# A change to a kernel

A Trainium2 kernel in Tile. Each change is traced through the code before it is run; then its result is given, and at the end why.

## The inputs

From the reference program:

~~~python
kernel_name = 'mk_adj_resnorm_d2_adj_512_9d5adf'
~~~

The reference program's inputs, by name, type and shape:

~~~text
x: float32 [4096, 512]
adj: int32 [4096, 4096]
L0_gnn_W_nb: float32 [512, 512]
L0_gnn_b_nb: float32 [512]
L0_gnn_W_line: float32 [512, 512]
L0_gnn_b_line: float32 [512]
L1_gnn_W: float32 [512, 512]
L1_gnn_bW: float32 [512]
L1_gnn_a1: float32 [512]
L1_gnn_b1: float32 []
L1_gnn_a2: float32 [512]
L1_gnn_b2: float32 []
~~~

## The kernel

This version passes the check below.

~~~python
from contextlib import ExitStack
import concourse.bass as bass
import concourse.tile as tile
from concourse import mybir
from concourse.bass import ds, ts
from concourse.masks import make_identity
from concourse._compat import with_exitstack
F32 = mybir.dt.float32
F32R = mybir.dt.float32r
BF16 = mybir.dt.bfloat16
U8 = mybir.dt.uint8
I32 = mybir.dt.int32
AF = mybir.ActivationFunctionType
ALU = mybir.AluOpType
AX = mybir.AxisListType
PSUM = bass.MemoryType.PSUM
DRAM = bass.MemoryType.DRAM
P = 128
NEIGHBORS = 64.0
EPS = 1e-5
NEG = -9000000000000000.0
STEEP = 2000.0
def interleave(n_steps, ahead, produce, consume):
    for s in range(n_steps + ahead):
        if s < n_steps:
            produce(s)
        if s >= ahead:
            consume(s - ahead)
@with_exitstack
def two_layer_adj_gnn(
    ctx: ExitStack,
    tc: tile.TileContext,
    x: bass.AP,
    adj: bass.AP,
    w_nb: bass.AP,
    b_nb: bass.AP,
    w_line: bass.AP,
    b_line: bass.AP,
    w: bass.AP,
    b_w: bass.AP,
    a1: bass.AP,
    b1: bass.AP,
    a2: bass.AP,
    b2: bass.AP,
    out: bass.AP,
):
    nc = tc.nc
    N, C = x.shape
    NB = N // P
    NC = C // P
    GB = 4
    NG = NB // GB
    CH = 2048
    NCH = N // CH
    x_blk = x.rearrange("(n p) c -> p n c", p=P)
    adj_blk = adj.rearrange("(n p) j -> n p j", p=P)
    out_blk = out.rearrange("(n p) c -> n p c", p=P)
    const = ctx.enter_context(tc.tile_pool(name="const", bufs=1))
    dram = ctx.enter_context(tc.tile_pool(name="dram", bufs=1, space=DRAM))
    stat = ctx.enter_context(tc.tile_pool(name="stat", bufs=4))
    ident = const.tile([P, P], F32, name="ident")
    make_identity(nc, ident)
    ident_h = const.tile([P, P], BF16, name="ident_h")
    nc.vector.tensor_copy(ident_h, ident)
    ones = const.tile([P, 1], F32, name="ones")
    nc.vector.memset(ones, 1.0)
    neg = const.tile([P, 1], F32, name="neg")
    nc.vector.memset(neg, NEG)
    steep = const.tile([P, 2], F32, name="steep")
    nc.vector.memset(steep[:, 0:1], -STEEP / 2)
    nc.vector.memset(steep[:, 1:2], STEEP / 2)
    neg_half = const.tile([P, 1], F32, name="neg_half")
    nc.vector.memset(neg_half, -0.5)
    x1_d = [dram.tile([P, C], F32, name=f"x1_d{i}") for i in range(NB)]
    own_d = [dram.tile([P, C], F32, name=f"own_d{i}") for i in range(NB)]
    keep_d = [dram.tile([P, N], BF16, name=f"keep_d{i}") for i in range(NB)]
    no_edge_d = [dram.tile([P, N], U8, name=f"no_edge_d{i}") for i in range(NB)]
    def transpose_to(dst, psum_pool, src_of, n, identity, dt):
        pt = psum_pool.tile([P, n, P], dt, name="pt")
        for k in range(n):
            nc.tensor.transpose(pt[:, k, :], src_of(k), identity)
        nc.scalar.copy(dst, pt)
    def layernorm(dst, y):
        st = stat.tile([P, nc.vector.BN_STATS_DIM], F32, name="st")
        nc.vector.bn_stats(st, y)
        mv = stat.tile([P, nc.vector.BN_AGGR_DIM], F32, name="mv")
        nc.vector.bn_aggr(mv, st)
        ve = stat.tile([P, 1], F32, name="ve")
        nc.vector.tensor_scalar_add(ve, mv[:, 1:2], EPS)
        rs = stat.tile([P, 1], F32, name="rs")
        nc.gpsimd.tensor_tensor(rs, ve, neg_half, ALU.pow)
        nc.vector.tensor_scalar(dst, y, mv[:, 0:1], rs, ALU.subtract, ALU.mult)
    with ExitStack() as l0:
        big = l0.enter_context(tc.tile_pool(name="l0_big", bufs=1))
        adj_p = l0.enter_context(tc.tile_pool(name="l0_adj", bufs=2))
        left_p = l0.enter_context(tc.tile_pool(name="l0_left", bufs=1))
        y_hi = big.tile([P, NB, C], F32R, name="y_hi")
        y_lo = big.tile([P, NB, C], F32R, name="y_lo")
        bias_nb = big.tile([P, C], F32, name="bias_nb")
        rcnt = big.tile([P, NB], F32, name="rcnt")
        some = big.tile([P, NB], F32, name="some")
        loaded = {}
        ends = {}
        def load_adj(s):
            i, h = divmod(s, NCH)
            a = adj_p.tile([P, CH], I32, name="a")
            nc.sync.dma_start(a, adj_blk[i][:, ts(h, CH)])
            loaded[s] = a
        def edges(s):
            i, h = divmod(s, NCH)
            if s == 0:
                load_adj(0)
            if s + 1 < NB * NCH:
                load_adj(s + 1)
            a = loaded.pop(s)
            edge = adj_p.tile([P, CH], BF16, name="edge")
            nc.scalar.activation(edge, a, AF.Sigmoid, bias=steep[:, 0:1], scale=STEEP)
            ne = adj_p.tile([P, CH], U8, name="ne")
            nc.scalar.activation(ne, a, AF.Sigmoid, bias=steep[:, 1:2], scale=-STEEP)
            nc.gpsimd.dma_start(no_edge_d[i][:, ts(h, CH)], ne)
            left = left_p.tile([P, CH], BF16, name="left")
            nc.vector.tensor_tensor_scan(
                left,
                ones.to_broadcast([P, CH]),
                edge,
                NEIGHBORS + 1.0 if h == 0 else ends[i],
                ALU.max,
                ALU.subtract,
            )
            end = stat.tile([P, 1], F32, name="end")
            nc.vector.tensor_copy(end, left[:, CH - 1 : CH])
            ends[i] = end
            keep = adj_p.tile([P, CH], BF16, name="keep")
            nc.vector.tensor_tensor(keep, edge, left, ALU.min)
            nc.gpsimd.dma_start(keep_d[i][:, ts(h, CH)], keep)
            if h == NCH - 1:
                cnt = stat.tile([P, 1], F32, name="cnt")
                nc.vector.tensor_scalar(cnt, end, 1.0, -1.0, ALU.max, ALU.mult)
                nc.vector.tensor_scalar_add(cnt, cnt, NEIGHBORS + 1.0)
                nc.vector.tensor_scalar(some[:, i : i + 1], cnt, 0.0, None, ALU.is_gt)
                nc.vector.tensor_scalar_max(cnt, cnt, 1.0)
                nc.vector.reciprocal(rcnt[:, i : i + 1], cnt)
        done = [0]
        def edges_until(s):
            while done[0] < min(s, NB * NCH):
                edges(done[0])
                done[0] += 1
        with ExitStack() as la:
            wp = la.enter_context(tc.tile_pool(name="l0_w", bufs=1))
            work = la.enter_context(tc.tile_pool(name="l0_work", bufs=2))
            ps_x = la.enter_context(tc.tile_pool(name="l0_ps_x", bufs=2, space=PSUM))
            ps_lin = la.enter_context(tc.tile_pool(name="l0_ps_lin", bufs=3, space=PSUM))
            bias_line = wp.tile([P, C], F32, name="bias_line")
            w_t = {}
            for name, src in (("nb", w_nb), ("line", w_line)):
                wt = wp.tile([P, NC, C], F32, name=f"wt_{name}")
                for c in range(NC):
                    wn = work.tile([P, C], F32, name="xb")
                    nc.scalar.dma_start(wn, src[ts(c, P), :])
                    transpose_to(
                        wt[:, :, ts(c, P)], ps_x, lambda k, wn=wn: wn[:, ts(k, P)], NC, ident, F32
                    )
                w_t[name] = wt
            nc.sync.dma_start(bias_nb, b_nb.partition_broadcast(P))
            nc.sync.dma_start(bias_line, b_line.partition_broadcast(P))
            def linear(lhs_t, rhs, name):
                pl = ps_lin.tile([P, C], F32, name=name)
                for k in range(NC):
                    nc.tensor.matmul(
                        pl, lhs_t[:, k, :], rhs[:, k, :], start=(k == 0), stop=(k == NC - 1)
                    )
                return pl
            xts = {}
            def load_xt(i):
                xb = work.tile([P, C], F32, name="xb")
                nc.sync.dma_start(xb, x_blk[:, i, :])
                xt = work.tile([P, NC, P], F32, name="xt")
                transpose_to(xt, ps_x, lambda k: xb[:, ts(k, P)], NC, ident, F32)
                xts[i] = xb, xt
            def maps(i):
                edges_until((i + 1) * 3 // 4)
                xb, xt = xts.pop(i)
                y = linear(xt, w_t["nb"], "py")
                nc.scalar.copy(y_hi[:, i, :], y)
                nc.vector.tensor_tensor(
                    y_lo[:, i, :], y, y_hi[:, i, :].bitcast(F32), ALU.subtract
                )
                t = work.tile([P, C], F32, name="t")
                nc.vector.tensor_tensor(
                    t, linear(xt, w_t["line"], "pl"), bias_line, ALU.add
                )
                nc.vector.scalar_tensor_tensor(t, t, 0.01, t, ALU.mult, ALU.max)
                nc.vector.tensor_tensor(t, t, xb, ALU.add)
                nc.gpsimd.dma_start(own_d[i], t)
            interleave(NB, 1, load_xt, maps)
        ktb_p = l0.enter_context(tc.tile_pool(name="l0_ktb", bufs=3))
        kt_p = l0.enter_context(tc.tile_pool(name="l0_kt", bufs=3))
        work = l0.enter_context(tc.tile_pool(name="l0_fin", bufs=2))
        ps_acc = l0.enter_context(tc.tile_pool(name="l0_ps_acc", bufs=3, space=PSUM))
        CB = CH // P
        KB = 8
        NS = NB // KB
        ktbs = {}
        kts = {}
        accs = {}
        def load_kt(s):
            i, h = divmod(s, NCH)
            ktb = ktb_p.tile([P, CB, P], BF16, name="ktb")
            nc.sync.dma_start_transpose(ktb, keep_d[i][:, ts(h, CH)])
            ktbs[s] = ktb
        def produce0(s):
            i, g = divmod(s, NS)
            if g == 0:
                edges_until(NB * 3 // 4 + 2 * (i + 1))
            n, r = divmod(s * KB, CB)
            if r == 0:
                if s == 0:
                    load_kt(0)
                if n + 1 < NB * NCH:
                    load_kt(n + 1)
            kt = kt_p.tile([P, KB, P], F32R, name="kt")
            nc.scalar.copy(kt, ktbs[n][:, ds(r, KB), :])
            kts[s] = kt
        def finish(i):
            y = work.tile([P, C], F32, name="own")
            nc.sync.dma_start(y, own_d[i])
            t = work.tile([P, C], F32, name="t")
            nc.vector.scalar_tensor_tensor(
                t, accs.pop(i), rcnt[:, i : i + 1], bias_nb, ALU.mult, ALU.add
            )
            nc.vector.scalar_tensor_tensor(t, t, 0.01, t, ALU.mult, ALU.max)
            nc.vector.scalar_tensor_tensor(
                y, t, some[:, i : i + 1], y, ALU.mult, ALU.add
            )
            layernorm(y, y)
            nc.gpsimd.dma_start(x1_d[i], y)
        def consume0(s):
            i, g = divmod(s, NS)
            if g == 0:
                accs[i] = ps_acc.tile([P, C], F32, name="acc")
            kt = kts.pop(s)
            for k in range(KB):
                j = g * KB + k
                for term in (y_hi, y_lo):
                    nc.tensor.matmul(
                        accs[i], kt[:, k, :], term[:, j, :],
                        start=(j == 0 and term is y_hi),
                        stop=(j == NB - 1 and term is y_lo),
                    )
            if g == 0 and i > 0:
                finish(i - 1)
        interleave(NB * NS, 2, produce0, consume0)
        finish(NB - 1)
    big = ctx.enter_context(tc.tile_pool(name="l1_big", bufs=1))
    ps_t = ctx.enter_context(tc.tile_pool(name="l1_ps_t", bufs=4, space=PSUM))
    ps_acc = ctx.enter_context(tc.tile_pool(name="l1_ps_acc", bufs=3, space=PSUM))
    wh = big.tile([P, NB, C], F32, name="wh")
    e1 = big.tile([P, NB], F32, name="e1")
    e2 = big.tile([P, NB], F32, name="e2")
    e2_row = big.tile([P, N], F32, name="e2_row")
    with ExitStack() as lw:
        wp = lw.enter_context(tc.tile_pool(name="l1_w", bufs=1))
        work = lw.enter_context(tc.tile_pool(name="l1_wwork", bufs=3))
        ws = wp.tile([P, NC, C], F32, name="ws")
        nc.sync.dma_start(ws, w.rearrange("(k p) c -> p k c", p=P))
        rows = {}
        for name, src, n in (
            ("b_w", b_w, C), ("a1", a1, C), ("a2", a2, C), ("b1", b1, 1), ("b2", b2, 1)
        ):
            rows[name] = wp.tile([P, n], F32, name=f"row_{name}")
            nc.sync.dma_start(rows[name], src.partition_broadcast(P))
        x1_ts = {}
        def produce_w(i):
            x1b = work.tile([P, C], F32, name="x1b")
            nc.sync.dma_start(x1b, x1_d[i])
            x1_ts[i] = work.tile([P, NC, P], F32, name="x1_t")
            transpose_to(x1_ts[i], ps_t, lambda k: x1b[:, ts(k, P)], NC, ident, F32)
        def consume_w(i):
            x1_t = x1_ts.pop(i)
            pw = ps_acc.tile([P, C], F32, name="acc")
            for k in range(NC):
                nc.tensor.matmul(
                    pw, x1_t[:, k, :], ws[:, k, :], start=(k == 0), stop=(k == NC - 1)
                )
            nc.vector.tensor_tensor(wh[:, i, :], pw, rows["b_w"], ALU.add)
            for e, a in ((e1, "a1"), (e2, "a2")):
                prod = work.tile([P, C], F32, name="prod")
                nc.vector.scalar_tensor_tensor(
                    prod, wh[:, i, :], 1.0, rows[a], ALU.mult, ALU.mult,
                    accum_out=e[:, i : i + 1],
                )
        interleave(NB, 2, produce_w, consume_w)
        nc.vector.tensor_scalar_add(e1, e1, rows["b1"])
        nc.vector.tensor_scalar_add(e2, e2, rows["b2"])
        for g in range(NG):
            cols = work.tile([P, GB, P], F32, name="cols")
            nc.vector.tensor_copy(
                cols, e2[:, ts(g, GB)].unsqueeze(2).to_broadcast([P, GB, P])
            )
            transpose_to(
                e2_row[:, ts(g, GB * P)].rearrange("p (k q) -> p k q", k=GB),
                ps_t, lambda k: cols[:, k, :], GB, ident, F32,
            )
    ep = ctx.enter_context(tc.tile_pool(name="l1_e", bufs=2))
    pt_p = ctx.enter_context(tc.tile_pool(name="l1_pt", bufs=4))
    yp = ctx.enter_context(tc.tile_pool(name="l1_y", bufs=2))
    probs = {}
    def attention(i):
        ne = ep.tile([P, N], U8, name="ne1")
        nc.sync.dma_start(ne, no_edge_d[i])
        e = ep.tile([P, N], F32, name="e")
        nc.vector.tensor_scalar(e, e2_row, e1[:, i : i + 1], None, ALU.add)
        nc.vector.scalar_tensor_tensor(e, e, 0.2, e, ALU.mult, ALU.max)
        nc.vector.copy_predicated(e, ne, neg.to_broadcast([P, N]))
        nm = stat.tile([P, 1], F32, name="nm")
        nc.vector.tensor_reduce(nm, e, AX.X, ALU.max, negate=True)
        total = stat.tile([P, 1], F32, name="total")
        nc.scalar.activation(e, e, AF.Exp, bias=nm, accum_out=total)
        nc.vector.reciprocal(total, total)
        probs[i] = e, total
    p_ts = {}
    accs1 = {}
    def produce1(s):
        i, g = divmod(s, NG)
        if g == 0 and i + 1 < NB:
            attention(i + 1)
        e = probs[i][0]
        p_ts[s] = pt_p.tile([P, GB, P], F32, name="p_t")
        transpose_to(
            p_ts[s], ps_t, lambda k: e[:, ts(g * GB + k, P)], GB, ident, F32
        )
    def consume1(s):
        i, g = divmod(s, NG)
        if g == 0:
            accs1[i] = ps_acc.tile([P, C], F32, name="acc")
        p_t = p_ts.pop(s)
        for k in range(GB):
            j = g * GB + k
            nc.tensor.matmul(
                accs1[i], p_t[:, k, :], wh[:, j, :], start=(j == 0), stop=(j == NB - 1)
            )
        if g == NG - 1:
            _, rtotal = probs.pop(i)
            x1b = yp.tile([P, C], F32, name="x1b")
            nc.scalar.dma_start(x1b, x1_d[i])
            y = yp.tile([P, C], F32, name="y")
            nc.vector.scalar_tensor_tensor(
                y, accs1.pop(i), rtotal, x1b, ALU.mult, ALU.add
            )
            layernorm(y, y)
            nc.sync.dma_start(out_blk[i], y)
    attention(0)
    interleave(NB * NG, 2, produce1, consume1)
_INS = [
    "x", "adj",
    "L0_gnn_W_nb", "L0_gnn_b_nb", "L0_gnn_W_line", "L0_gnn_b_line",
    "L1_gnn_W", "L1_gnn_bW", "L1_gnn_a1", "L1_gnn_b1", "L1_gnn_a2", "L1_gnn_b2",
]
_OUTS = [((4096, 512), "float32")]
def kernel(**inputs):
    import numpy as _np
    import concourse.bacc as _bacc
    import concourse.tile as _tile
    from concourse import mybir as _mybir
    from concourse.bass_utils import run_bass_kernel_spmd as _run
    nc = _bacc.Bacc("TRN2", target_bir_lowering=False, num_devices=1)
    arrays, args = {}, []
    for name in _INS:
        a = _np.ascontiguousarray(inputs[name])
        if a.ndim == 0:
            a = a.reshape(1)
        arrays[f"in_{name}_dram"] = a
        args.append(nc.dram_tensor(f"in_{name}_dram", a.shape, _mybir.dt.from_np(a.dtype), kind="ExternalInput").ap())
    for i, (shape, dtype) in enumerate(_OUTS):
        dt = _mybir.dt.from_np(_np.dtype(dtype))
        args.append(nc.dram_tensor(f"out_{i}_dram", shape, dt, kind="ExternalOutput").ap())
    with _tile.TileContext(nc) as tc:
        two_layer_adj_gnn(tc, *args)
    r = _run(nc, [arrays], core_ids=[0])
    got = tuple(r.results[0][f"out_{i}_dram"] for i in range(len(_OUTS)))
    return got[0]
~~~

## The check

Each version is built for the chip and then run in the instruction-level simulator with its race detector on. The run must end, and the outputs must be finite and agree with the reference within bounds. A version can fail by a data race, a semaphore race, a deadlock, NaN or inf, wrong values, a read of memory that it has not written, or a refusal by the build. The simulator fills memory that was never written with NaN and refuses most reads of bytes that still belong to an earlier tile. Tile gives a tile its slot at its first write; tiles of one tag take their slots in the order in which the code first writes them, while other ready work may be reordered; a deadlock over slots is found when the kernel is built. The race detector takes semaphore waits and drains, with what follows from them, as order. Queue order serves between TensorE's matmuls and transposes, except in the row-tile case below; on another engine it does not order a compute instruction's write after an earlier compute instruction's read, whatever the distance. It also counts as data races, when nothing orders them, two engines on one PSUM bank and 32-partition quadrant, reads included; two matmuls from different row tiles of one tiling mode into one bank and quadrant; and two Pool instructions in which different Q7 cores both read or both write the same 16 partitions, the cores being counted from each operand's start partition. A wait on an engine's compute instruction covers its earlier compute instructions. Most reads of SBUF or PSUM bytes last written under another tensor's name are refused, padding included.

## Change 1, to the kernel above

~~~diff
--- before.py
+++ after.py
@@ -18,14 +18,8 @@
 P = 128
 NEIGHBORS = 64.0
 EPS = 1e-5
-NEG = -9000000000000000.0
-STEEP = 2000.0
-def interleave(n_steps, ahead, produce, consume):
-    for s in range(n_steps + ahead):
-        if s < n_steps:
-            produce(s)
-        if s >= ahead:
-            consume(s - ahead)
+FAR = 1e30
+STEEP = 4000.0
 @with_exitstack
 def two_layer_adj_gnn(
     ctx: ExitStack,
@@ -48,39 +42,53 @@
     N, C = x.shape
     NB = N // P
     NC = C // P
+    NT = NB // 2
+    CH = 2048
+    NCH = N // CH
     GB = 4
     NG = NB // GB
-    CH = 2048
-    NCH = N // CH
-    x_blk = x.rearrange("(n p) c -> p n c", p=P)
-    adj_blk = adj.rearrange("(n p) j -> n p j", p=P)
-    out_blk = out.rearrange("(n p) c -> n p c", p=P)
+    def by_block(ap):
+        v = ap.rearrange("(t p r) c -> t r p c", p=P, r=2)
+        return lambda b: v[b // 2, b % 2]
+    x_blk, adj_blk, out_blk = by_block(x), by_block(adj), by_block(out)
+    ctx.enter_context(tc.manual_schedule())
     const = ctx.enter_context(tc.tile_pool(name="const", bufs=1))
     dram = ctx.enter_context(tc.tile_pool(name="dram", bufs=1, space=DRAM))
-    stat = ctx.enter_context(tc.tile_pool(name="stat", bufs=4))
+    stat = ctx.enter_context(tc.tile_pool(name="stat", bufs=6))
+    ps_s = ctx.enter_context(tc.tile_pool(name="ps_s", bufs=2, space=PSUM))
+    ps_acc = ctx.enter_context(tc.tile_pool(name="ps_acc", bufs=6, space=PSUM))
     ident = const.tile([P, P], F32, name="ident")
     make_identity(nc, ident)
-    ident_h = const.tile([P, P], BF16, name="ident_h")
-    nc.vector.tensor_copy(ident_h, ident)
-    ones = const.tile([P, 1], F32, name="ones")
+    ones = const.tile([P, P], F32, name="ones")
     nc.vector.memset(ones, 1.0)
-    neg = const.tile([P, 1], F32, name="neg")
-    nc.vector.memset(neg, NEG)
+    two = const.tile([P, 1], F32, name="two")
+    nc.vector.memset(two, 2.0)
     steep = const.tile([P, 2], F32, name="steep")
-    nc.vector.memset(steep[:, 0:1], -STEEP / 2)
-    nc.vector.memset(steep[:, 1:2], STEEP / 2)
+    nc.vector.memset(steep[:, 0:1], -0.5 * STEEP)
+    nc.vector.memset(steep[:, 1:2], -1.5 * STEEP)
+    far = const.tile([P, 1], F32, name="far")
+    nc.vector.memset(far, FAR)
     neg_half = const.tile([P, 1], F32, name="neg_half")
     nc.vector.memset(neg_half, -0.5)
-    x1_d = [dram.tile([P, C], F32, name=f"x1_d{i}") for i in range(NB)]
-    own_d = [dram.tile([P, C], F32, name=f"own_d{i}") for i in range(NB)]
-    keep_d = [dram.tile([P, N], BF16, name=f"keep_d{i}") for i in range(NB)]
-    no_edge_d = [dram.tile([P, N], U8, name=f"no_edge_d{i}") for i in range(NB)]
-    def transpose_to(dst, psum_pool, src_of, n, identity, dt):
-        pt = psum_pool.tile([P, n, P], dt, name="pt")
+    bias_nb = const.tile([P, C], F32, name="bias_nb")
+    wa = const.tile([P, 2, NC], F32, name="wa")
+    wa_row = const.tile([P, 2, C], F32, name="wa_row")
+    ca = const.tile([P, 2], F32, name="ca")
+    b12 = const.tile([P, 2], F32, name="b12")
+    ends = const.tile([P, NB], F32, name="ends")
+    rcnt = const.tile([P, NB], F32, name="rcnt")
+    some = const.tile([P, NB], F32, name="some")
+    none = const.tile([P, NB], F32, name="none")
+    e12 = const.tile([P, 2, NB], F32, name="e12")
+    own_d = [dram.tile([P, C], F32, name=f"own_d{b}") for b in range(NB)]
+    x1_d = [dram.tile([P, C], F32, name=f"x1_d{b}") for b in range(NB)]
+    code_d = [dram.tile([P, N // 2], BF16, name=f"code_d{b}") for b in range(NB)]
+    def transpose_to(dst, src_of, n):
+        pt = ps_s.tile([P, n, P], F32, name="pt")
         for k in range(n):
-            nc.tensor.transpose(pt[:, k, :], src_of(k), identity)
+            nc.tensor.transpose(pt[:, k, :], src_of(k), ident)
         nc.scalar.copy(dst, pt)
-    def layernorm(dst, y):
+    def ln_stats(y):
         st = stat.tile([P, nc.vector.BN_STATS_DIM], F32, name="st")
         nc.vector.bn_stats(st, y)
         mv = stat.tile([P, nc.vector.BN_AGGR_DIM], F32, name="mv")
@@ -89,268 +97,445 @@
         nc.vector.tensor_scalar_add(ve, mv[:, 1:2], EPS)
         rs = stat.tile([P, 1], F32, name="rs")
         nc.gpsimd.tensor_tensor(rs, ve, neg_half, ALU.pow)
-        nc.vector.tensor_scalar(dst, y, mv[:, 0:1], rs, ALU.subtract, ALU.mult)
+        return mv, rs
+    def ln_apply(y, stats):
+        mv, rs = stats
+        nc.vector.tensor_scalar(y, y, mv[:, 0:1], rs, ALU.subtract, ALU.mult)
     with ExitStack() as l0:
+        adj_p = l0.enter_context(tc.tile_pool(name="l0_adj", bufs=2))
         big = l0.enter_context(tc.tile_pool(name="l0_big", bufs=1))
-        adj_p = l0.enter_context(tc.tile_pool(name="l0_adj", bufs=2))
-        left_p = l0.enter_context(tc.tile_pool(name="l0_left", bufs=1))
         y_hi = big.tile([P, NB, C], F32R, name="y_hi")
         y_lo = big.tile([P, NB, C], F32R, name="y_lo")
-        bias_nb = big.tile([P, C], F32, name="bias_nb")
-        rcnt = big.tile([P, NB], F32, name="rcnt")
-        some = big.tile([P, NB], F32, name="some")
         loaded = {}
-        ends = {}
+        edge_of = {}
+        seen_of = {}
         def load_adj(s):
-            i, h = divmod(s, NCH)
-            a = adj_p.tile([P, CH], I32, name="a")
-            nc.sync.dma_start(a, adj_blk[i][:, ts(h, CH)])
-            loaded[s] = a
-        def edges(s):
-            i, h = divmod(s, NCH)
-            if s == 0:
-                load_adj(0)
-            if s + 1 < NB * NCH:
-                load_adj(s + 1)
-            a = loaded.pop(s)
-            edge = adj_p.tile([P, CH], BF16, name="edge")
-            nc.scalar.activation(edge, a, AF.Sigmoid, bias=steep[:, 0:1], scale=STEEP)
-            ne = adj_p.tile([P, CH], U8, name="ne")
-            nc.scalar.activation(ne, a, AF.Sigmoid, bias=steep[:, 1:2], scale=-STEEP)
-            nc.gpsimd.dma_start(no_edge_d[i][:, ts(h, CH)], ne)
-            left = left_p.tile([P, CH], BF16, name="left")
-            nc.vector.tensor_tensor_scan(
-                left,
-                ones.to_broadcast([P, CH]),
-                edge,
-                NEIGHBORS + 1.0 if h == 0 else ends[i],
-                ALU.max,
-                ALU.subtract,
-            )
-            end = stat.tile([P, 1], F32, name="end")
-            nc.vector.tensor_copy(end, left[:, CH - 1 : CH])
-            ends[i] = end
-            keep = adj_p.tile([P, CH], BF16, name="keep")
-            nc.vector.tensor_tensor(keep, edge, left, ALU.min)
-            nc.gpsimd.dma_start(keep_d[i][:, ts(h, CH)], keep)
-            if h == NCH - 1:
-                cnt = stat.tile([P, 1], F32, name="cnt")
-                nc.vector.tensor_scalar(cnt, end, 1.0, -1.0, ALU.max, ALU.mult)
-                nc.vector.tensor_scalar_add(cnt, cnt, NEIGHBORS + 1.0)
-                nc.vector.tensor_scalar(some[:, i : i + 1], cnt, 0.0, None, ALU.is_gt)
-                nc.vector.tensor_scalar_max(cnt, cnt, 1.0)
-                nc.vector.reciprocal(rcnt[:, i : i + 1], cnt)
+            if s < NB * NCH:
+                b, h = divmod(s, NCH)
+                a = adj_p.tile([P, CH], I32, name="a")
+                nc.sync.dma_start(a, adj_blk(b)[:, ts(h, CH)])
+                loaded[s] = a
+        def edge(s):
+            if s < NB * NCH:
+                edge_of[s] = adj_p.tile([P, CH], BF16, name="edge")
+                nc.scalar.activation(
+                    edge_of[s], loaded.pop(s), AF.Sigmoid, bias=steep[:, 0:1], scale=STEEP
+                )
+        def scan(s):
+            if s < NB * NCH:
+                b, h = divmod(s, NCH)
+                left = adj_p.tile([P, CH], BF16, name="left")
+                e = edge_of.pop(s)
+                end = ends[:, b : b + 1]
+                nc.vector.tensor_tensor_scan(
+                    left, two.to_broadcast([P, CH]), e,
+                    NEIGHBORS + 2.0 if h == 0 else end, ALU.max, ALU.subtract,
+                )
+                nc.vector.tensor_copy(end, left[:, CH - 1 : CH])
+                nc.vector.tensor_tensor(left, e, left, ALU.mult)
+                seen_of[s] = left
+                if h == NCH - 1 and b % 2:
+                    count(b - 1)
+        def count(b):
+            two_b = slice(b, b + 2)
+            cnt = stat.tile([P, 2], F32, name="cnt")
+            nc.vector.tensor_scalar(cnt, ends[:, two_b], 2.0, -1.0, ALU.max, ALU.mult)
+            nc.vector.tensor_scalar_add(cnt, cnt, NEIGHBORS + 2.0)
+            nc.vector.tensor_scalar(some[:, two_b], cnt, 0.0, None, ALU.is_gt)
+            nc.vector.tensor_scalar_max(cnt, cnt, 1.0)
+            nc.vector.reciprocal(rcnt[:, two_b], cnt)
+        def pack(s):
+            if 0 <= s < NB * NCH:
+                b, h = divmod(s, NCH)
+                code = adj_p.tile([P, CH // 2], BF16, name="code")
+                nc.scalar.copy(code.bitcast(U8), seen_of.pop(s))
+                nc.gpsimd.dma_start(code_d[b][:, ts(h, CH // 2)], code)
         done = [0]
-        def edges_until(s):
-            while done[0] < min(s, NB * NCH):
-                edges(done[0])
+        def codes_until(s):
+            while done[0] < min(s, NB * NCH + 1):
+                q = done[0]
+                if q == 0:
+                    load_adj(0)
+                    load_adj(1)
+                    edge(0)
+                load_adj(q + 2)
+                edge(q + 1)
+                scan(q)
+                pack(q - 1)
                 done[0] += 1
         with ExitStack() as la:
             wp = la.enter_context(tc.tile_pool(name="l0_w", bufs=1))
             work = la.enter_context(tc.tile_pool(name="l0_work", bufs=2))
-            ps_x = la.enter_context(tc.tile_pool(name="l0_ps_x", bufs=2, space=PSUM))
-            ps_lin = la.enter_context(tc.tile_pool(name="l0_ps_lin", bufs=3, space=PSUM))
+            AHEAD = 22 / NB
             bias_line = wp.tile([P, C], F32, name="bias_line")
             w_t = {}
-            for name, src in (("nb", w_nb), ("line", w_line)):
+            xbs, xts, pys, pls = {}, {}, {}, {}
+            def load_x(i):
+                if i < NB:
+                    xbs[i] = work.tile([P, C], F32, name="xb", bufs=4)
+                    nc.sync.dma_start(xbs[i], x_blk(i))
+            def turn_x(i):
+                if i < NB:
+                    xts[i] = work.tile([P, NC, P], F32, name="xt")
+                    transpose_to(xts[i], lambda k: xbs[i][:, ts(k, P)], NC)
+            def load_w(name, src):
                 wt = wp.tile([P, NC, C], F32, name=f"wt_{name}")
                 for c in range(NC):
-                    wn = work.tile([P, C], F32, name="xb")
+                    wn = work.tile([P, C], F32, name="t")
                     nc.scalar.dma_start(wn, src[ts(c, P), :])
-                    transpose_to(
-                        wt[:, :, ts(c, P)], ps_x, lambda k, wn=wn: wn[:, ts(k, P)], NC, ident, F32
-                    )
+                    transpose_to(wt[:, :, ts(c, P)], lambda k: wn[:, ts(k, P)], NC)
                 w_t[name] = wt
-            nc.sync.dma_start(bias_nb, b_nb.partition_broadcast(P))
-            nc.sync.dma_start(bias_line, b_line.partition_broadcast(P))
-            def linear(lhs_t, rhs, name):
-                pl = ps_lin.tile([P, C], F32, name=name)
+            def linear(lhs_t, name):
+                pl = ps_acc.tile([P, C], F32, name="acc")
                 for k in range(NC):
                     nc.tensor.matmul(
-                        pl, lhs_t[:, k, :], rhs[:, k, :], start=(k == 0), stop=(k == NC - 1)
+                        pl, lhs_t[:, k, :], w_t[name][:, k, :],
+                        start=(k == 0), stop=(k == NC - 1),
                     )
                 return pl
-            xts = {}
-            def load_xt(i):
-                xb = work.tile([P, C], F32, name="xb")
-                nc.sync.dma_start(xb, x_blk[:, i, :])
-                xt = work.tile([P, NC, P], F32, name="xt")
-                transpose_to(xt, ps_x, lambda k: xb[:, ts(k, P)], NC, ident, F32)
-                xts[i] = xb, xt
-            def maps(i):
-                edges_until((i + 1) * 3 // 4)
-                xb, xt = xts.pop(i)
-                y = linear(xt, w_t["nb"], "py")
-                nc.scalar.copy(y_hi[:, i, :], y)
+            def fold_w():
+                rows = adj_p.tile([P, CH], I32, name="a").bitcast(F32)
+                for k, src in enumerate((a1, a2, b_w)):
+                    nc.sync.dma_start(rows[:, ts(k, C)], src.partition_broadcast(P))
+                nc.sync.dma_start(b12[:, 0:1], b1.partition_broadcast(P))
+                nc.sync.dma_start(b12[:, 1:2], b2.partition_broadcast(P))
+                for c in range(NC + 1):
+                    if c < NC:
+                        wn = work.tile([P, C], F32, name="t")
+                        nc.sync.dma_start(wn, w[ts(c, P), :])
+                    else:
+                        wn = rows[:, ts(2, C)]
+                    for k in range(2):
+                        nc.vector.scalar_tensor_tensor(
+                            rows[:, ts(3, C)], wn, 1.0, rows[:, ts(k, C)], ALU.mult, ALU.mult,
+                            accum_out=wa[:, k, c : c + 1] if c < NC else ca[:, k : k + 1],
+                        )
+                nc.vector.tensor_tensor(ca, ca, b12, ALU.add)
+                for k in range(2):
+                    cols = work.tile([P, NC, P], F32, name="t")
+                    nc.vector.tensor_copy(
+                        cols, wa[:, k, :].unsqueeze(2).to_broadcast([P, NC, P])
+                    )
+                    transpose_to(
+                        wa_row[:, k, :].rearrange("p (c q) -> p c q", c=NC),
+                        lambda c: cols[:, c, :], NC,
+                    )
+            def own(i):
+                t = work.tile([P, C], F32, name="t")
+                nc.vector.tensor_tensor(t, pls.pop(i), bias_line, ALU.add)
+                nc.vector.scalar_tensor_tensor(t, t, 0.01, t, ALU.mult, ALU.max)
+                nc.vector.tensor_tensor(t, t, xbs.pop(i), ALU.add)
+                nc.gpsimd.dma_start(own_d[i], t)
+            for i in range(3):
+                load_x(i)
+            load_w("nb", w_nb)
+            nc.gpsimd.dma_start(bias_line, b_line.partition_broadcast(P))
+            nc.gpsimd.dma_start(bias_nb, b_nb.partition_broadcast(P))
+            turn_x(0)
+            for i in range(NB):
+                load_x(i + 3)
+                turn_x(i + 1)
+                xt = xts.pop(i)
+                pys[i] = linear(xt, "nb")
+                if i == 0:
+                    load_w("line", w_line)
+                pls[i] = linear(xt, "line")
+                nc.scalar.copy(y_hi[:, i, :], pys[i])
+                if i > 0:
+                    own(i - 1)
+                if i == 2:
+                    fold_w()
+                if i > 2:
+                    codes_until(int((i + 1) * AHEAD))
                 nc.vector.tensor_tensor(
-                    y_lo[:, i, :], y, y_hi[:, i, :].bitcast(F32), ALU.subtract
-                )
-                t = work.tile([P, C], F32, name="t")
-                nc.vector.tensor_tensor(
-                    t, linear(xt, w_t["line"], "pl"), bias_line, ALU.add
-                )
-                nc.vector.scalar_tensor_tensor(t, t, 0.01, t, ALU.mult, ALU.max)
-                nc.vector.tensor_tensor(t, t, xb, ALU.add)
-                nc.gpsimd.dma_start(own_d[i], t)
-            interleave(NB, 1, load_xt, maps)
-        ktb_p = l0.enter_context(tc.tile_pool(name="l0_ktb", bufs=3))
-        kt_p = l0.enter_context(tc.tile_pool(name="l0_kt", bufs=3))
-        work = l0.enter_context(tc.tile_pool(name="l0_fin", bufs=2))
-        ps_acc = l0.enter_context(tc.tile_pool(name="l0_ps_acc", bufs=3, space=PSUM))
-        CB = CH // P
+                    y_lo[:, i, :], pys.pop(i), y_hi[:, i, :].bitcast(F32), ALU.subtract
+                )
+            own(NB - 1)
+        ktb_p = l0.enter_context(tc.tile_pool(name="l0_ktb", bufs=3, reuse_waits="tile"))
+        work = l0.enter_context(tc.tile_pool(name="l0_fin", bufs=2, reuse_waits="tile"))
         KB = 8
         NS = NB // KB
-        ktbs = {}
-        kts = {}
-        accs = {}
-        def load_kt(s):
-            i, h = divmod(s, NCH)
-            ktb = ktb_p.tile([P, CB, P], BF16, name="ktb")
-            nc.sync.dma_start_transpose(ktb, keep_d[i][:, ts(h, CH)])
-            ktbs[s] = ktb
-        def produce0(s):
+        RATE = 1.5
+        start = done[0]
+        ktbs, kts, accs, owns, fin = {}, {}, {}, {}, {}
+        def load_kt(b):
+            if b < NB:
+                ktbs[b] = ktb_p.tile([P, NT, P], BF16, name="ktb")
+                nc.sync.dma_start_transpose(ktbs[b], code_d[b])
+        def make_kt(s):
+            if s < NB * NS:
+                b, g = divmod(s, NS)
+                kts[s] = ktb_p.tile([P, KB // 2, 2, P], F32R, name="kt")
+                bytes_ = ktbs[b].bitcast(U8)[:, ts(g, KB // 2), :]
+                nc.scalar.activation(
+                    kts[s], bytes_.rearrange("p t (i r) -> p t r i", r=2),
+                    AF.Sigmoid, bias=steep[:, 1:2], scale=STEEP,
+                )
+        def finish(i, g):
+            if i < 0:
+                return
+            if g == 0:
+                t = work.tile([P, C], F32, name="t")
+                nc.vector.scalar_tensor_tensor(
+                    t, accs.pop(i), rcnt[:, i : i + 1], bias_nb, ALU.mult, ALU.add
+                )
+                nc.scalar.activation(t, t, AF.Prelu, alpha=0.01)
+                fin[i] = t
+            elif g == 1:
+                t, y = fin[i], owns.pop(i)
+                nc.vector.scalar_tensor_tensor(
+                    y, t, some[:, i : i + 1], y, ALU.mult, ALU.add
+                )
+                fin[i] = y, ln_stats(y)
+            elif g == 2:
+                y, stats = fin[i]
+                ln_apply(y, stats)
+                nc.gpsimd.dma_start(x1_d[i], y)
+            else:
+                y, _ = fin.pop(i)
+                for k in range(2):
+                    junk = work.tile([P, C], F32, name="junk", bufs=1)
+                    nc.vector.scalar_tensor_tensor(
+                        junk, y, 1.0, wa_row[:, k, :], ALU.mult, ALU.mult,
+                        accum_out=e12[:, k, i : i + 1],
+                    )
+        load_kt(0)
+        load_kt(1)
+        make_kt(0)
+        make_kt(1)
+        for s in range(NB * NS):
             i, g = divmod(s, NS)
+            make_kt(s + 2)
             if g == 0:
-                edges_until(NB * 3 // 4 + 2 * (i + 1))
-            n, r = divmod(s * KB, CB)
-            if r == 0:
-                if s == 0:
-                    load_kt(0)
-                if n + 1 < NB * NCH:
-                    load_kt(n + 1)
-            kt = kt_p.tile([P, KB, P], F32R, name="kt")
-            nc.scalar.copy(kt, ktbs[n][:, ds(r, KB), :])
-            kts[s] = kt
-        def finish(i):
-            y = work.tile([P, C], F32, name="own")
-            nc.sync.dma_start(y, own_d[i])
-            t = work.tile([P, C], F32, name="t")
-            nc.vector.scalar_tensor_tensor(
-                t, accs.pop(i), rcnt[:, i : i + 1], bias_nb, ALU.mult, ALU.add
-            )
-            nc.vector.scalar_tensor_tensor(t, t, 0.01, t, ALU.mult, ALU.max)
-            nc.vector.scalar_tensor_tensor(
-                y, t, some[:, i : i + 1], y, ALU.mult, ALU.add
-            )
-            layernorm(y, y)
-            nc.gpsimd.dma_start(x1_d[i], y)
-        def consume0(s):
-            i, g = divmod(s, NS)
-            if g == 0:
+                load_kt(i + 2)
                 accs[i] = ps_acc.tile([P, C], F32, name="acc")
+            if g == 2:
+                owns[i] = work.tile([P, C], F32, name="own")
+                nc.sync.dma_start(owns[i], own_d[i])
             kt = kts.pop(s)
             for k in range(KB):
                 j = g * KB + k
                 for term in (y_hi, y_lo):
                     nc.tensor.matmul(
-                        accs[i], kt[:, k, :], term[:, j, :],
+                        accs[i], kt[:, k // 2, k % 2, :], term[:, j, :],
                         start=(j == 0 and term is y_hi),
                         stop=(j == NB - 1 and term is y_lo),
                     )
-            if g == 0 and i > 0:
-                finish(i - 1)
-        interleave(NB * NS, 2, produce0, consume0)
-        finish(NB - 1)
-    big = ctx.enter_context(tc.tile_pool(name="l1_big", bufs=1))
-    ps_t = ctx.enter_context(tc.tile_pool(name="l1_ps_t", bufs=4, space=PSUM))
-    ps_acc = ctx.enter_context(tc.tile_pool(name="l1_ps_acc", bufs=3, space=PSUM))
+            finish(i - 1, g)
+            codes_until(start + int((s + 1) * RATE / NS))
+        for g in range(NS):
+            finish(NB - 1, g)
+    tile_p = lambda name, bufs: ctx.enter_context(
+        tc.tile_pool(name=name, bufs=bufs, reuse_waits="tile")
+    )
+    xp = tile_p("l1_x", 2)
+    big = tile_p("l1_big", 1)
+    ctp = tile_p("l1_ct", 2)
+    ep = tile_p("l1_e", 2)
+    ws = xp.tile([P, NC, C], F32, name="ws", bufs=1)
+    nc.sync.dma_start(ws, w.rearrange("(k p) c -> p k c", p=P))
+    bias_w = xp.tile([P, C], F32, name="bias_w", bufs=1)
+    nc.sync.dma_start(bias_w, b_w.partition_broadcast(P))
     wh = big.tile([P, NB, C], F32, name="wh")
-    e1 = big.tile([P, NB], F32, name="e1")
-    e2 = big.tile([P, NB], F32, name="e2")
     e2_row = big.tile([P, N], F32, name="e2_row")
-    with ExitStack() as lw:
-        wp = lw.enter_context(tc.tile_pool(name="l1_w", bufs=1))
-        work = lw.enter_context(tc.tile_pool(name="l1_wwork", bufs=3))
-        ws = wp.tile([P, NC, C], F32, name="ws")
-        nc.sync.dma_start(ws, w.rearrange("(k p) c -> p k c", p=P))
-        rows = {}
-        for name, src, n in (
-            ("b_w", b_w, C), ("a1", a1, C), ("a2", a2, C), ("b1", b1, 1), ("b2", b2, 1)
-        ):
-            rows[name] = wp.tile([P, n], F32, name=f"row_{name}")
-            nc.sync.dma_start(rows[name], src.partition_broadcast(P))
-        x1_ts = {}
-        def produce_w(i):
-            x1b = work.tile([P, C], F32, name="x1b")
-            nc.sync.dma_start(x1b, x1_d[i])
-            x1_ts[i] = work.tile([P, NC, P], F32, name="x1_t")
-            transpose_to(x1_ts[i], ps_t, lambda k: x1b[:, ts(k, P)], NC, ident, F32)
-        def consume_w(i):
-            x1_t = x1_ts.pop(i)
-            pw = ps_acc.tile([P, C], F32, name="acc")
-            for k in range(NC):
+    wh_sum = big.tile([P, C], F32, name="wh_sum")
+    e2_fifth = big.tile([P, NB], F32, name="e2_fifth")
+    x1bs, x1ts, pws, cts, nats, uvs, ms = {}, {}, {}, {}, {}, {}, {}
+    p_ts, accs1, zs, zaccs, ys = {}, {}, {}, {}, {}
+    def load_x1(i):
+        if i < NB:
+            x1bs[i] = xp.tile([P, C], F32, name="x1b", bufs=4)
+            nc.sync.dma_start(x1bs[i], x1_d[i])
+    def turn_x1(i):
+        if i < NB:
+            x1ts[i] = xp.tile([P, NC, P], F32, name="x1_t")
+            x1b = x1bs.pop(i)
+            transpose_to(x1ts[i], lambda k: x1b[:, ts(k, P)], NC)
+    def finish_wh(i):
+        nc.vector.tensor_tensor(wh[:, i, :], pws.pop(i), bias_w, ALU.add)
+        if i == 0:
+            nc.vector.tensor_copy(wh_sum, wh[:, 0, :])
+        else:
+            nc.vector.tensor_tensor(wh_sum, wh_sum, wh[:, i, :], ALU.add)
+    def spread(cols):
+        t = xp.tile([P, GB, P], F32, name="cols")
+        nc.vector.tensor_copy(t, cols.unsqueeze(2).to_broadcast([P, GB, P]))
+        return t
+    def fill_e2_row(g):
+        cols = spread(e12[:, 1, ts(g, GB)])
+        transpose_to(
+            e2_row[:, ts(g, GB * P)].rearrange("q (t p r) -> q t r p", t=GB // 2, r=2),
+            lambda k: cols[:, k, :], GB,
+        )
+    def load_ct(g):
+        if g < NG:
+            cts[g] = ctp.tile([P, NT, GB, P], BF16, name="ct")
+            for k in range(GB):
+                nc.sync.dma_start_transpose(cts[g][:, :, k, :], code_d[g * GB + k])
+    def load_nat(b):
+        nats[b] = xp.tile([P, N // 2], BF16, name="nat")
+        nc.sync.dma_start(nats[b], code_d[b])
+    HALF = N // 2
+    def greatest(b, h):
+        g, k = divmod(b, GB)
+        if h == 0:
+            load_nat(b)
+            if k == 0:
+                ms[g] = stat.tile([P, GB], F32, name="m", bufs=2)
+        pen = xp.tile([P, HALF], BF16, name="pen")
+        nc.scalar.activation(
+            pen, nats[b].bitcast(U8)[:, ts(h, HALF)], AF.Relu, bias=far, scale=-FAR
+        )
+        m = ms[g][:, k : k + 1]
+        nc.vector.tensor_tensor_reduce(
+            pen, e2_row[:, ts(h, HALF)], pen, 1.0, -FAR if h == 0 else m,
+            ALU.subtract, ALU.max, m,
+        )
+    def shifts(g):
+        e1 = e12[:, 0, ts(g, GB)]
+        m = ms.pop(g)
+        nc.vector.tensor_tensor(m, m, e1, ALU.add)
+        nc.vector.scalar_tensor_tensor(m, m, 0.2, m, ALU.mult, ALU.max)
+        uv = stat.tile([P, 2, GB], F32, name="uv", bufs=2)
+        nc.vector.tensor_tensor(uv[:, 0, :], e1, m, ALU.subtract)
+        nc.vector.scalar_tensor_tensor(uv[:, 1, :], e1, 0.2, m, ALU.mult, ALU.subtract)
+        rows = []
+        for k in range(2):
+            cols = spread(uv[:, k, :])
+            row = xp.tile([P, GB, P], F32, name=f"row{k}")
+            transpose_to(row, lambda b: cols[:, b, :], GB)
+            rows.append(row)
+        uvs[g] = rows
+    def produce(q):
+        g, t = divmod(q, NT)
+        p0 = ep.tile([P, 2, GB * P], F32, name="p0", bufs=4)
+        p1 = ep.tile([P, 2, GB * P], F32, name="p1")
+        for r in range(2):
+            b = 2 * t + r
+            for dst, row, e in ((p0, uvs[g][0], e12[:, 1, b : b + 1]), (p1, uvs[g][1], e2_fifth[:, b : b + 1])):
+                nc.scalar.activation(
+                    dst[:, r, :], row.rearrange("p k i -> p (k i)"), AF.Exp, bias=e
+                )
+        nc.vector.tensor_tensor(p0, p0, p1, ALU.max)
+        code = cts[g][:, t, :, :].rearrange("p k i -> p (k i)").bitcast(U8)
+        nc.vector.tensor_tensor(p0, p0, code.rearrange("p (x r) -> p r x", r=2), ALU.min)
+        if t == 0:
+            zaccs[g] = ep.tile([P, 2, GB * P], F32, name="zacc")
+            nc.vector.tensor_copy(zaccs[g], p0)
+        else:
+            nc.vector.tensor_tensor(zaccs[g], zaccs[g], p0, ALU.add)
+        if t == NT - 1:
+            z = zaccs[g]
+            nc.vector.tensor_tensor(z[:, 0, :], z[:, 0, :], z[:, 1, :], ALU.add)
+        p_ts[q] = p0
+    def consume(q):
+        g, t = divmod(q, NT)
+        p0 = p_ts.pop(q)
+        if t == 0:
+            accs1[g] = []
+        if t == NT - 1:
+            z = zaccs.pop(g)
+            zs[g] = ps_s.tile([P, GB], F32, name="pt")
+            for k in range(GB):
                 nc.tensor.matmul(
-                    pw, x1_t[:, k, :], ws[:, k, :], start=(k == 0), stop=(k == NC - 1)
-                )
-            nc.vector.tensor_tensor(wh[:, i, :], pw, rows["b_w"], ALU.add)
-            for e, a in ((e1, "a1"), (e2, "a2")):
-                prod = work.tile([P, C], F32, name="prod")
-                nc.vector.scalar_tensor_tensor(
-                    prod, wh[:, i, :], 1.0, rows[a], ALU.mult, ALU.mult,
-                    accum_out=e[:, i : i + 1],
-                )
-        interleave(NB, 2, produce_w, consume_w)
-        nc.vector.tensor_scalar_add(e1, e1, rows["b1"])
-        nc.vector.tensor_scalar_add(e2, e2, rows["b2"])
-        for g in range(NG):
-            cols = work.tile([P, GB, P], F32, name="cols")
-            nc.vector.tensor_copy(
-                cols, e2[:, ts(g, GB)].unsqueeze(2).to_broadcast([P, GB, P])
+                    zs[g][:, k : k + 1], z[:, 0, ts(k, P)], ones[:, 0:1], start=True, stop=True
+                )
+        for k in range(GB):
+            if t == 0:
+                accs1[g].append(ps_acc.tile([P, C], F32, name="acc"))
+            for r in range(2):
+                nc.tensor.matmul(
+                    accs1[g][k], p0[:, r, ts(k, P)], wh[:, 2 * t + r, :],
+                    start=(t == 0 and r == 0), stop=(t == NT - 1 and r == 1),
+                )
+    def end_sums(g):
+        cols = ts(g, GB)
+        for k in range(GB):
+            b = g * GB + k
+            y = ep.tile([P, C], F32, name="y", bufs=5)
+            nc.vector.scalar_tensor_tensor(
+                y, wh_sum, none[:, b : b + 1], accs1[g][k], ALU.mult, ALU.add
             )
-            transpose_to(
-                e2_row[:, ts(g, GB * P)].rearrange("p (k q) -> p k q", k=GB),
-                ps_t, lambda k: cols[:, k, :], GB, ident, F32,
+            ys[b] = y
+        accs1.pop(g)
+        rz = stat.tile([P, GB], F32, name="rz", bufs=2)
+        nc.vector.scalar_tensor_tensor(
+            rz, none[:, cols], float(N), zs.pop(g), ALU.mult, ALU.add
+        )
+        nc.vector.reciprocal(rz, rz)
+        zs[g] = rz
+    def end_stats(b):
+        y, (g, k) = ys[b], divmod(b, GB)
+        nc.vector.scalar_tensor_tensor(
+            y, y, zs[g][:, k : k + 1], x1bs.pop(b), ALU.mult, ALU.add
+        )
+        ys[b] = y, ln_stats(y)
+    def end_out(b):
+        y, stats = ys.pop(b)
+        ln_apply(y, stats)
+        nc.gpsimd.dma_start(out_blk(b), y)
+    for i in range(3):
+        load_x1(i)
+    load_ct(0)
+    nc.vector.tensor_scalar(none, some, -1.0, 1.0, ALU.mult, ALU.add)
+    for k in range(2):
+        nc.vector.tensor_scalar_add(e12[:, k, :], e12[:, k, :], ca[:, k : k + 1])
+    nc.vector.tensor_scalar_mul(e2_fifth, e12[:, 1, :], 0.2)
+    turn_x1(0)
+    turn_x1(1)
+    LEAD = 2
+    for i in range(NB):
+        load_x1(i + 3)
+        pw = ps_acc.tile([P, C], F32, name="acc")
+        x1t = x1ts.pop(i)
+        for k in range(NC):
+            nc.tensor.matmul(
+                pw, x1t[:, k, :], ws[:, k, :], start=(k == 0), stop=(k == NC - 1)
             )
-    ep = ctx.enter_context(tc.tile_pool(name="l1_e", bufs=2))
-    pt_p = ctx.enter_context(tc.tile_pool(name="l1_pt", bufs=4))
-    yp = ctx.enter_context(tc.tile_pool(name="l1_y", bufs=2))
-    probs = {}
-    def attention(i):
-        ne = ep.tile([P, N], U8, name="ne1")
-        nc.sync.dma_start(ne, no_edge_d[i])
-        e = ep.tile([P, N], F32, name="e")
-        nc.vector.tensor_scalar(e, e2_row, e1[:, i : i + 1], None, ALU.add)
-        nc.vector.scalar_tensor_tensor(e, e, 0.2, e, ALU.mult, ALU.max)
-        nc.vector.copy_predicated(e, ne, neg.to_broadcast([P, N]))
-        nm = stat.tile([P, 1], F32, name="nm")
-        nc.vector.tensor_reduce(nm, e, AX.X, ALU.max, negate=True)
-        total = stat.tile([P, 1], F32, name="total")
-        nc.scalar.activation(e, e, AF.Exp, bias=nm, accum_out=total)
-        nc.vector.reciprocal(total, total)
-        probs[i] = e, total
-    p_ts = {}
-    accs1 = {}
-    def produce1(s):
-        i, g = divmod(s, NG)
-        if g == 0 and i + 1 < NB:
-            attention(i + 1)
-        e = probs[i][0]
-        p_ts[s] = pt_p.tile([P, GB, P], F32, name="p_t")
-        transpose_to(
-            p_ts[s], ps_t, lambda k: e[:, ts(g * GB + k, P)], GB, ident, F32
-        )
-    def consume1(s):
-        i, g = divmod(s, NG)
-        if g == 0:
-            accs1[i] = ps_acc.tile([P, C], F32, name="acc")
-        p_t = p_ts.pop(s)
-        for k in range(GB):
-            j = g * GB + k
-            nc.tensor.matmul(
-                accs1[i], p_t[:, k, :], wh[:, j, :], start=(j == 0), stop=(j == NB - 1)
-            )
-        if g == NG - 1:
-            _, rtotal = probs.pop(i)
-            x1b = yp.tile([P, C], F32, name="x1b")
-            nc.scalar.dma_start(x1b, x1_d[i])
-            y = yp.tile([P, C], F32, name="y")
-            nc.vector.scalar_tensor_tensor(
-                y, accs1.pop(i), rtotal, x1b, ALU.mult, ALU.add
-            )
-            layernorm(y, y)
-            nc.sync.dma_start(out_blk[i], y)
-    attention(0)
-    interleave(NB * NG, 2, produce1, consume1)
+        pws[i] = pw
+        turn_x1(i + 2)
+        if 2 <= i < 2 + NG:
+            fill_e2_row(i - 2)
+        if 12 <= i < 12 + 2 * GB:
+            greatest(*divmod(i - 12, 2))
+        if i == 22:
+            shifts(0)
+        if i > 0:
+            finish_wh(i - 1)
+        if i >= NB - LEAD:
+            produce(i - NB + LEAD)
+    finish_wh(NB - 1)
+    all_sum = ps_acc.tile([P, C], F32, name="acc")
+    nc.tensor.matmul(all_sum, ones, wh_sum, start=True, stop=True)
+    nc.scalar.copy(wh_sum, all_sum)
+    NQ = NG * NT
+    for q in range(LEAD, NQ + LEAD):
+        g, t = divmod(q, NT)
+        if q < NQ:
+            produce(q)
+        consume(q - LEAD)
+        if t == LEAD and g < NG:
+            load_ct(g + 1)
+        if t == LEAD - 1 and g > 0:
+            for k in range(GB):
+                load_x1((g - 1) * GB + k)
+            end_sums(g - 1)
+        if g > 0:
+            if LEAD <= t < LEAD + GB:
+                end_stats((g - 1) * GB + t - LEAD)
+            if LEAD < t <= LEAD + GB:
+                end_out((g - 1) * GB + t - LEAD - 1)
+        if g + 1 < NG:
+            if 5 <= t < 5 + 2 * GB:
+                k, h = divmod(t - 5, 2)
+                greatest((g + 1) * GB + k, h)
+            if t == 13:
+                shifts(g + 1)
+    for k in range(GB):
+        end_stats((NG - 1) * GB + k)
+        if k > 0:
+            end_out((NG - 1) * GB + k - 1)
+    end_out(NB - 1)
 _INS = [
     "x", "adj",
     "L0_gnn_W_nb", "L0_gnn_b_nb", "L0_gnn_W_line", "L0_gnn_b_line",
~~~

### Trace

1. The diff in order.
- Constants: `NEG` becomes `FAR = 1e30`, `STEEP = 4000.0`; `interleave` goes.
- Layout: `by_block` maps row 256t+2p+r to block 2t+r, partition p; `manual_schedule()` is entered.
- PSUM: `ps_s` (2) and `ps_acc` (6).
- `const` gains `wa`, `wa_row`, `ca`, `ends`, `rcnt`, `some`, `none`, `e12`.
- DRAM: `keep_d` and `no_edge_d` become one `code_d`, two bytes per BF16.
- Layer 0, first part: tags `a`, `edge`, `left`, `code`, `xb` (4), `xt`, `t`; `fold_w`.
- Layer 0, second part: `ktb`, `kt` (3 each), `t`, `own`, `junk`, finish in four stages.
- Layer 1: pools `l1_x`, `l1_big`, `l1_ct`, `l1_e`; transposed scores, sums through `zacc`, delayed ends.

2. Code values. The scan is `max(2, state) - edge` from 66. Edge 1 leaves 65, edge 64 leaves 2, edge 65 leaves 1, edge 66 leaves max(2,1)-1=1. `e * left` is 0 without an edge, 1 for a dropped edge, at least 2 for a kept one. `steep[:, 1:2] = -6000` with scale 4000 gives sigmoid arguments of -2000 at 1 and +2000 at 2. `count` gives 66-max(2,end), at most 64. Values agree.

3. Byte layout. BF16 column m=128t+q holds bytes 256t+2q and 256t+2q+1. The transpose puts it at partition q, slot t; `"p t (i r) -> p t r i"` yields block 2t+r. `kt[:, k // 2, k % 2, :]` meets `term[:, j, :]` for j=8g+k, which is the same block. The mapping holds.

4. Is `code_d[b]` written before `load_kt(b)`? Start: int(32·22/32)=22, so packs 0..20 exist. `load_kt(31)` is issued in block 29, after s+1=116: 22+int(43.5)=65, so pack(63) is done. For b=30, done is 64 against the needed 63. For b=2 at the first trip, pack(5) is long past. Closed by `codes_until(start + int((s + 1) * RATE / NS))`.

5. Slots in the code pipeline at step q: `a` holds q+1 and q+2; `edge` q and q+1; `left` q-1 and q. Two slots suffice each. `kt` holds s, s+1, s+2; `ktb` i, i+1, i+2; `own` two.

6. `xb` has four slots. At i=1, `load_x(4)` is written ahead of `own(0)`, which still reads xb 0, so five tiles overlap: 0,1,2,3,4. Is this a cycle? By queues, the SP DMA waits for VectorE's `own(0)`; that needs `pls[0]` and `y_lo` of block 0, which of the x blocks need only x 0 and x 1, already loaded. Nothing there depends on x 4, so per-engine order has no cycle. Whether `manual_schedule` fixes one global order, in which the release would come too late, is not shown. It remains a deadlock risk.

7. PSUM. `pt` is 4·128·4=2048 bytes, one bank; `acc` one bank; 2+6=8 banks, exactly full. In layer 1 accs of group g-1 are read by `end_sums` at t=1, before `consume` of the new group at t=2. The four `zs` matmuls each start and stop alone on separate columns; clearing of bits leaves data, as the Trainium skill's PSUM page states, so the sums stay.

8. Softmax. `pen` is 1e30 at code 0 and 0 above. For a row with edges, m is the largest e2 over edges; leaky of e1+m is the shift, and `max(exp(u+e2), exp(v+0.2*e2))` is at most about 1 on edges, so `min(code)` leaves it; non-edges become 0. For a row with no edges, u is about 2e29 and Exp gives inf, then min with 0 gives 0. Whether the inputs hold such a row is not printed. A possible E.

9. Operands. `fill_e2_row` hands `nc.scalar.copy` a destination `[P,2,2,P]` and a source `[P,4,P]`: 512 elements each, unequal ranks. Whether the builder takes that is not shown. One PSUM input per VectorE instruction holds: `accs1[g][k]` with SBUF `wh_sum`, and `zs.pop(g)` with `none`. GpSimd touches only SBUF.

10. SBUF limit: the Trainium skill's SBUF page gives 224 KiB active less 16 KiB descriptor scratch, 208 KiB = 212992 bytes per partition.
`const`: ident 512, ones 512, bias_nb 2048, wa_row 4096, e12 256, four [P,NB] 512, seven small 224; total 8160. `stat`: five tags of six slots 960, three of two 192; total 1152. Together 9312.

11. Layer 0, first part: big 131072; adj 16384+8192+8192+4096=36864; weights 18432; work 8192+4096+4096=16384. Sum 202752, plus 9312 = 212064. It fits with about 800 bytes left. The second part replaces 34816 by 24576+10240=34816, the same total.

12. Layer 1, all pools opened on `ctx` and live together.
- `l1_x`: ws 8192, bias_w 2048, x1b 8192, x1_t 4096, cols 4096, nat 8192, pen 2·2048·2=8192, row0 and row1 8192; 51200.
- `l1_big`: wh 65536, e2_row 16384, wh_sum 2048, e2_fifth 128; 84096.
- `l1_ct`: 16·4·128·2=16384, twice; 32768.
- `l1_e`: p0 16384, p1 8192, zacc 8192, y 5·2048=10240; 43008.
Sum 211072, plus 9312 = 220384.

13. Can anything be released? `l0` has closed by then, so its 128 KiB is already excluded. `const` and `stat` stay open, since `ones`, `e12` and `ln_stats` are used in layer 1. No tag is shared between these pools. 220384 exceeds 212992 by 7392 bytes. It would fit if the descriptor scratch were not reserved, but this kernel issues DMAs from `nc.gpsimd`, whose rings live in that scratch.

14. Remaining layer 1 order. `p0` holds q-2..q in four slots; `zacc` g is first written at t=0 while g-1 is consumed at t=1, two slots. `row0` and `row1` of g+1 come at t=13 with g still read, two slots. `ct` g+1 is loaded at t=2 after g-1's last use. These close.

15. Weighing. The space excess is met at build time and holds on every schedule. The `xb` overlap and the rank mismatch depend on unseen builder rules; inf depends on the inputs. The forecast is a build refusal for lack of SBUF space in layer 1, with doubt about the exact reserve.

Verdict before the run: the build refuses it (chance of passing: 42 in 100).

### Result

The version was refused by the build.

~~~text
ValueError: Not enough space for pool "l1_e" with 42 kb per partition, max_allocated=0 in MemoryType.SB. There was 34.625 kb per partition left
  Pool allocated at kernel.py:328
  line 563, in kernel: two_layer_adj_gnn(tc, *args)
~~~

## Trying a fix

Steps 10 to 13 found it: `l1_e` asks for 42 kb, the trace's 43008 bytes, and 34.625 kb is left, so 7.375 kb is missing, 160 bytes more than step 13's excess. Slots beyond the live count can go: one of `p0`, one of `pen`.

~~~diff
--- before.py
+++ after.py
@@ -383,5 +383,5 @@
             if k == 0:
                 ms[g] = stat.tile([P, GB], F32, name="m", bufs=2)
-        pen = xp.tile([P, HALF], BF16, name="pen")
+        pen = xp.tile([P, HALF], BF16, name="pen", bufs=1)
         nc.scalar.activation(
             pen, nats[b].bitcast(U8)[:, ts(h, HALF)], AF.Relu, bias=far, scale=-FAR
@@ -409,5 +409,5 @@
     def produce(q):
         g, t = divmod(q, NT)
-        p0 = ep.tile([P, 2, GB * P], F32, name="p0", bufs=4)
+        p0 = ep.tile([P, 2, GB * P], F32, name="p0", bufs=3)
         p1 = ep.tile([P, 2, GB * P], F32, name="p1")
         for r in range(2):
~~~

`l1_e` falls to 38 kb and `pen` raises the space left to 38.625 kb, 640 bytes to spare. `produce(q)` reuses the slot of q-3, consumed one trip earlier; each `pen` is read before the next is written. Since 42 kb already counts `y`, the code was walked past the rank mismatch. The `xb` overlap of step 6, races and values remain untested. Chance of passing: 75 in 100.

The patched version stopped with an error in the simulator.

~~~text
NotImplementedError: the simulator doesn't model ACTIVATE function Prelu
~~~

### A second try, on top of the first

The first fault is gone: the build accepts the pools, and the run stopped in the simulator on something the space refusal had hidden. The message names the ACTIVATE function Prelu. Change 1 brought it in at one place, the `g == 0` branch of `finish`: `nc.scalar.activation(t, t, AF.Prelu, alpha=0.01)`, in place of the earlier VectorE line. The other functions asked of ScalarE are Sigmoid, Relu, Exp and plain copies; none of them is Prelu. The repair has to supply the leaky slope 0.01 on `t` without that function. `scalar_tensor_tensor(t, t, 0.01, t, ALU.mult, ALU.max)` gives max(0.01t, t), which is t above zero and 0.01t below, exactly what `own` computes for the other branch. It needs no new tile, and the four-stage `finish` stays as the change set it up.

~~~diff
--- before.py
+++ after.py
@@ -280,5 +280,5 @@
                     t, accs.pop(i), rcnt[:, i : i + 1], bias_nb, ALU.mult, ALU.add
                 )
-                nc.scalar.activation(t, t, AF.Prelu, alpha=0.01)
+                nc.vector.scalar_tensor_tensor(t, t, 0.01, t, ALU.mult, ALU.max)
                 fin[i] = t
             elif g == 1:
~~~

Prelu no longer occurs. The new line works in place on one SBUF tile, as `own` does, and Tile orders it after the line that reads `accs`; no slot or byte is added. That the simulator ran at all means the slot order, `xb` included, was accepted. Left open are the calls it had not yet reached in layer 1, such as `tensor_tensor_reduce`, the Exp overflow of a row without edges, and races. Chance of passing: 74 in 100.

The patched version passed the check.

The run confirms both patches together: the pools fit, and the simulator meets no function it lacks. The patched version was not run on a chip. The first patch cures the refusal. The second computes the same slope on another engine: it only takes away a function that the simulator does not model, and no message shows that a chip would have met a fault there. The first gives up one `p0` slot, so `produce` is held closer to `consume`, and the `pen` overlap: ScalarE fills the next `pen` only after VectorE has read the last. The 0.01 slope moves from ScalarE back to VectorE. No hunk was tested alone.

## Why change 1 failed

Pools that are open together must fit in one partition, less the descriptor scratch, as the Trainium skill's SBUF page gives it; the build enforces this. `tile_p` opens `l1_x`, `l1_big`, `l1_ct` and `l1_e` on `ctx`, beside `const` and `stat`, and the `l0` pools are closed by then. Before the change layer 1 kept the layer weights in `lw`, which closed before the attention pools opened, and it had no transposed codes or `zacc`.

A second fault lay behind the first. The check's simulator evaluates only the activation functions it models, and Prelu is not among them. The version before the change took the 0.01 slope with `scalar_tensor_tensor` on VectorE, so it never asked for one. That message is a limit of the simulator; it says nothing about values.

On a chip. The build refuses this version, so no program exists and nothing reaches a chip.

The trace in hindsight. The forecast of a refusal for space was right, and steps 12 and 13 decided it; the four layer 1 pool sums recount correctly. The trace did not question Prelu, which the refusal hid until the first try.

Step 13 is false in "exceeds 212992 by 7392 bytes": the message gives 43008 - 35456 = 7552. The missing 160 bytes lie outside `l1_e`; no printed line shows their source.

The patched version keeps the five overlapping `xb` tiles of step 6 and the unequal ranks of step 9, so the check accepts both. Both doubts rested on unseen builder rules.

Step 8's inf for a row without edges follows from the code: m is near -1e30, so u is near 2e29 and Exp overflows. The min with code 0 turns that value into 0, so it is an inf in `p0` and not one shown to reach the output. The patched version keeps it and passed. Whether the inputs hold such a row is not shown.

To carry over. When a change restructures pools, add up every tag's bytes times its `bufs` for all pools open at once, phase by phase, and compare with the roughly 208 KiB usable per partition, leaving a little room for bytes that no printed line accounts for; here the later phase overflowed although the 128 KiB pair `y_hi` and `y_lo` was already gone. Then look at each function the change newly calls, since a refusal by the build hides what the simulator would say of it.
